# A change to a kernel

A Trainium2 kernel in raw Bass. Each change is traced through the code before it is run; then its result is given, and at the end why.

## The inputs

From the reference program:

~~~python
kernel_name = 'mk_conv_attn_hybrid_d4_conv_nhwc128_2ca581'
~~~

The reference program's inputs, by name, type and shape:

~~~text
x: float32 [4, 48, 48, 128]
L0_conv_in_proj_w: float32 [512, 128]
L0_conv_conv_w: float32 [256, 1, 3, 3]
L0_conv_conv_b: float32 [256]
L0_conv_x_proj_w: float32 [4, 40, 256]
L0_conv_dt_proj_w: float32 [4, 256, 8]
L0_conv_dt_proj_b: float32 [4, 256]
L0_conv_A_logs: float32 [1024, 16]
L0_conv_Ds: float32 [1024]
L0_conv_norm_g: float32 [256]
L0_conv_norm_b: float32 [256]
L0_conv_out_proj_w: float32 [128, 256]
L1_conv_kernel: float32 [3, 3, 128, 128]
L1_conv_bias: float32 [128]
L1_conv_offset_w: float32 [3, 3, 128, 18]
L1_conv_offset_b: float32 [18]
L2_attn_Wq: float32 [128, 128]
L2_attn_bq: float32 [128]
L2_attn_Wk: float32 [128, 128]
L2_attn_bk: float32 [128]
L2_attn_Wv: float32 [128, 128]
L2_attn_bv: float32 [128]
L2_attn_Wo: float32 [128, 128]
L2_attn_bo: float32 [128]
L2_ffn_router_w: float32 [128, 8]
L2_ffn_router_b: float32 [8]
L2_ffn_expert_w: float32 [8, 128, 128]
L2_ffn_expert_b: float32 [8, 128]
L3_attn_Wq: float32 [128, 128]
L3_attn_Wk: float32 [128, 128]
L3_attn_Wv: float32 [128, 128]
L3_ffn_sigma: float32 [16]
L3_ffn_phi: float32 [4096, 16]
L3_ffn_M_u: float32 [4, 3, 128, 128]
L3_ffn_M_phi_plus: float32 [4, 16, 128, 128]
L3_ffn_M_phi_minus: float32 [4, 16, 128, 128]
L3_ffn_log_weights: float32 [4]
L3_ffn_gumbel: float32 [4]
~~~

## The kernel

This version passes the check below. Parts that the changes do not touch are left out, as marked.

~~~python
from contextlib import ExitStack
import numpy as np
import concourse.bass as bass
from concourse import mybir
F32 = mybir.dt.float32
BF16 = mybir.dt.bfloat16
F16 = mybir.dt.float16
I32 = mybir.dt.int32
U32 = mybir.dt.uint32
ALU = mybir.AluOpType
ACT = mybir.ActivationFunctionType
AX = mybir.AxisListType
ds = bass.ds
P = 128
NB, HH, WW, C = 4, 48, 48, 128
L = HH * WW
NT = NB * L
BANK = 512
class Steps:
    def __init__(self, eng, sem, base=0):
        self.eng, self.sem, self.base, self.n = eng, sem, base, 0
    def mark(self, ins):
        ins.then_inc(self.sem, 1)
        self.n += 1
    def wait(self):
        self.eng.wait_ge(self.sem, self.base + self.n)
    def link(self, ins):
        self.mark(ins)
        self.wait()
class Semaphores:
    def __init__(self, nc, ctx, prefix):
        self.nc, self.ctx, self.prefix, self.made = nc, ctx, prefix, []
    def __call__(self, name):
        self.made.append(self.ctx.enter_context(self.nc.semaphore(self.prefix + name)))
        return self.made[-1]
    def clear(self):
        with self.nc.Block() as block:
            @block.gpsimd
            def _(pool):
                for s in self.made:
                    pool.sem_clear(s)
DI, NS, RK, KD = 256, 16, 8, 4
RC = 384
NRC = L // RC
PW = WW + 2
NTE = 5
LB = RC // P
NCH = KD * NRC
NSTEP = NCH * NS
# ... lines 50 to 56 stand in the diff
            return ctx.enter_context(nc.sbuf_tensor("l0_" + name, shape, dt))
        sem = Semaphores(nc, ctx, "l0_")
        ps = w["psum"]
        in_w = sb("in_w", [P, 2 * DI])
        conv_w = sb("conv_w", [P, 2, 9])
        conv_b = sb("conv_b", [P, 2])
        xp_w = sb("xp_w", [P, KD, 2, RK + 2 * NS])
        dtp_w = sb("dtp_w", [64, KD, DI])
        A = sb("A", [P, KD, 2, NS])
        Dk = sb("Dk", [P, KD, 2])
        Dsum = sb("Dsum", [P, 2])
        ng = sb("ng", [P, 2])
        nb = sb("nb", [P, 2])
        out_w = sb("out_w", [P, 2, C])
        ident = sb("ident", [P, P])
        gmat = sb("gmat", [P, P])
        ones_d = sb("ones_d", [P, P])
        diag = sb("diag", [P, 2, NTE, P])
        gnx = sb("gnx", [P, L])
        stats = sb("stats", [P, NRC, 6])
        mv = sb("mv", [P, 2])
        m2 = sb("m2", [P, 2])
        gst = sb("gst", [P, 4])
        xc = sb("xc", [P, 2, L])
        yT = sb("yT", [P, 2, L // P, DI])
        arena = sb("arena", [P, 29688 + 6 * RC])
        def cut(at, n):
            return arena[:, at:at + n]
        xpad = cut(0, 2 * PW * PW).rearrange("p (h y x) -> p h y x", h=2, y=PW)
        sig = cut(2 * PW * PW, 2 * RC).rearrange("p (r l) -> p r l", r=2)
        hbuf = cut(0, NS * RX).rearrange("p (n l) -> p n l", n=NS)
        dtv, dtu = (cut(12384 + 1536 * i, 4 * RC).rearrange("p (r h l) -> p r h l", r=2, h=2) for i in range(2))
        dtuT = cut(15456, 4 * RC).rearrange("p (r t d) -> p r t d", r=2, t=LB)
        soft = cut(16992, 2 * RC).rearrange("p (h l) -> p h l", h=2)
        xT = cut(29688, 6 * RC).rearrange("p (r t d) -> p r t d", r=3, t=LB)
        diagB = cut(19296, 3 * RC).rearrange("p (r t l) -> p r t l", r=3, t=LB)
        decay = cut(20448, NDC * RX).rearrange("p (r l) -> p r l", r=NDC)
        hC = cut(23544, NHC * 2 * RC).rearrange("p (r h l) -> p r h l", r=NHC, h=2)
        Cs = cut(26616, NCS * RC).rearrange("p (r l) -> p r l", r=NCS)
        low = cut(28920, 2 * RC).rearrange("p (r l) -> p r l", r=2)
        BT = sb("BT", [P, 2, LB, NS])
        gate = cut(0, 2 * L).rearrange("p (h l) -> p h l", h=2)
        sq = cut(4608, 4 * RC).rearrange("p (r h l) -> p r h l", r=2, h=2)
        rs = cut(6144, 2 * RC).rearrange("p (r l) -> p r l", r=2)
        xres = cut(6912, L)
        yacc = cut(9216, 2 * L).rearrange("p (h l) -> p h l", h=2)
        s_x, s_a, s_v, s_gm, s_px = (sem(n) for n in ("x_loaded", "act_step", "dve_step", "gn_mean", "xin_made"))
        s_cv, s_cs, s_tap, s_mz = (sem(n) for n in ("conv_made", "conv_summed", "tap_added", "pad_zeroed"))
        scan_sem = Semaphores(nc, ctx, "l0s_")
        s_id, s_rows, s_lo, s_dtp, s_btp, s_bt, s_sf, s_dt, s_du, s_tp, s_tc = (scan_sem(n) for n in (
            "ident_laid", "rows_made", "rows_copied", "dt_projected", "B_turned", "B_copied", "softplus_step", "dt_made",
            "dtu_made", "dtu_turned", "dtu_copied"))
        s_xT, s_dg, s_x2, s_exp, s_scan, s_hc, s_y, s_ye = (scan_sem(n) for n in (
            "input_turned", "B_diagonal", "input_made", "decay_made", "scanned", "hC_made", "y_summed", "y_kept"))
        s_nil, s_cr = scan_sem("nil_columns"), scan_sem("carried")
        s_cw = [scan_sem(f"C_rows_stored_{r}") for r in range(2)]
        s_cl = [scan_sem(f"C_laid_{r}") for r in range(NCS)]
        s_xr, s_st, s_z, s_sg, s_gt, s_mn, s_ce, s_sq, s_vr, s_ln, s_rs, s_sc, s_gy, s_o, s_res = (sem(n) for n in (
            "x_again", "stored", "gate_proj", "gate_sigmoid", "gate_made", "mean", "centred", "squared", "var",
            "log_var", "rstd", "scaled", "gated", "out_made", "residual"))
        s_p1, s_tn, s_td = sem("pe1"), sem("sum_turned"), sem("sum_added")
        s_gs, s_ra = sem("gn_step"), sem("gn_rstd")
        NGS = NRC + 6
        group_ps = ps[:, 6 * BANK:6 * BANK + 2]
        def gn_part(dve, j, i, st):
            if i == 0:
                dve.wait_ge(s_x, 16 * j + 16)
            st.mark(dve.bn_stats(stats[:, i, :], gnx[:, i * RC:(i + 1) * RC]))
        def gn_moments(dve, j, st):
            st.wait()
            dve.tensor_copy(m2[:, 0:1], stats[:, 0, 0:1])
            st.link(dve.bn_aggr(mv[:], stats[:]))
            st.link(dve.tensor_tensor(m2[:, 1:2], mv[:, 0:1], mv[:, 0:1], ALU.mult))
            st.link(dve.tensor_tensor(m2[:, 1:2], m2[:, 1:2], mv[:, 1:2], ALU.add))
            dve.tensor_copy(m2[:, 0:1], mv[:, 0:1]).then_inc(s_gm, 1)
        def gn_variance(dve, j, st):
            dve.wait_ge(s_p1, j + 1)
            st.link(dve.tensor_copy(gst[:, 0:2], group_ps))
            st.link(dve.tensor_tensor(gst[:, 2:3], gst[:, 0:1], gst[:, 0:1], ALU.mult))
            dve.tensor_tensor(gst[:, 3:4], gst[:, 1:2], gst[:, 2:3], ALU.subtract).then_inc(s_gm, 1)
# ... lines 137 to 150 left out
        with nc.Block() as block:
            loads = [(in_w[:], w["in_w"]), (conv_w[:], w["conv_w"]), (conv_b[:], w["conv_b"]), (xp_w[:], w["xp_w"]),
                     (dtp_w[32:33 + RK], w["dtp_w"]), (A[:], w["A_logs"]), (Dk[:], w["Ds"]),
# ... lines 154 to 188 left out
        for b in range(NB):
            with nc.Block() as block:
                NPB = 2 * NRC
                @block.vector
                def _(dve):
                    st = Steps(dve, s_v, b * NPB)
                    def rows(ap):
                        return ap.rearrange("p (y x) -> p y x", y=8)
# ... lines 197 to 201 left out
                    for n in range(NPB):
# ... lines 203 to 206 left out
                        for t in range(NTE, 9):
                            src = xpad[:, h, 8 * c + t // 3:8 * c + t // 3 + 8, t % 3:t % 3 + WW]
                            if t == NTE:
                                ins = dve.tensor_scalar(rows(xs), src, conv_w[:, h, t:t + 1], conv_b[:, h:h + 1], ALU.mult, ALU.add)
                            else:
                                ins = dve.scalar_tensor_tensor(rows(xs), src, conv_w[:, h, t:t + 1], rows(xs), ALU.mult, ALU.add)
                            ins.then_inc(s_tap, 1)
# ... lines 214 to 225 left out
                    act.preload_act_table_set("sigmoid_and_others")
                    act.wait_ge(s_mz, b + 1)
                    for n in range(NPB):
                        h, c = n // NRC, n % NRC
                        act.wait_ge(s_px, b * NPB + n + 1)
                        at.mark(act.activation(xpad[:, h, 1 + 8 * c:9 + 8 * c, 1:1 + WW],
                                               ps[:, BANK * (1 + n % 3):BANK * (1 + n % 3) + RC].rearrange("p (y x) -> p y x", y=8),
                                               ACT.Copy))
                    for n in range(NPB):
                        h, c = n // NRC, n % NRC
                        act.wait_ge(s_cs, b * NPB + n + 1)
                        if n >= 2:
                            act.wait_ge(s_v, b * NPB + n - 1)
                        at.mark(act.activation(sig[:, n % 2, :], xc[:, h, c * RC:(c + 1) * RC], ACT.Sigmoid))
                @block.gpsimd
                def _(pool):
                    pool.memset(xpad[:, :, 0:PW:PW - 1, :], 0.0)
                    pool.memset(xpad[:, :, 1:PW - 1, 0:PW:PW - 1], 0.0).then_inc(s_mz, 1)
                    pool.wait_ge(s_st, (b + 1) * NRC * 16)
                @block.tensor
                def _(pe):
                    pe.wait_ge(s_gs, b * NGS + NGS)
                    for n in range(NPB):
                        h, c = n // NRC, n % NRC
                        if n >= 3:
                            pe.wait_ge(s_a, b * 2 * NPB + n - 2)
                        pe.matmul(ps[:, BANK * (1 + n % 3):BANK * (1 + n % 3) + RC], in_w[:, h * P:(h + 1) * P],
                                  gnx[:, c * RC:(c + 1) * RC], start=True, stop=True).then_inc(s_px, 1)
                    pe.wait_ge(s_a, b * 2 * NPB + NPB)
                    for n in range(NPB):
                        h, c = n // NRC, n % NRC
                        if n >= 4:
                            pe.wait_ge(s_cs, b * NPB + n - 3)
                        for t in range(NTE):
                            mm = pe.matmul(ps[:, BANK * (4 + n % 4):BANK * (4 + n % 4) + RC], diag[:, h, t, :],
                                           xpad[:, h, 8 * c + t // 3:8 * c + t // 3 + 8, t % 3:t % 3 + WW],
                                           start=(t == 0), stop=(t == NTE - 1))
                        mm.then_inc(s_cv, 1)
            with nc.Block() as block:
                def chunk(g):
                    k, j = g // NRC, g % NRC
                    col = (NRC - 1 - j) * RC if k >= 2 else j * RC
                    return k, slice(col, col + RC)
                def inputs(g, h):
                    k, cs = chunk(g)
                    if k % 2 == 0:
                        return xc[:, h, cs]
                    return xc[:, h, :].rearrange("p (y x) -> p x y", y=HH)[:, cs.start // HH:cs.stop // HH, :]
                turned = [s for s in range(NSTEP) if s % NS in TURNED]
                straight = [s for s in range(NSTEP) if s % NS not in TURNED]
                rank = {s: i for own in (turned, straight) for i, s in enumerate(own)}
                ident_ps = ps[:, 6 * BANK:6 * BANK + P]
                work = 7 * BANK
                def delta_ps(g, h):
                    o = work if g else 2 * BANK * h
                    return ps[:, o:o + RC]
                def turned_dtu_ps(g):
                    return work if g else 4 * BANK
                x2_ps = [ps[:, 2 * BANK * r + X2_AT:2 * BANK * r + X2_AT + RX] for r in range(2)]
                def half(h):
                    return slice(2 + h * (RC + 2), 2 + h * (RC + 2) + RC)
                def halves(row):
                    return row[:, 2:2 * RC + 6].rearrange("p (h l) -> p h l", h=2)[:, :, 0:RC]
                y_ps = ps[:, 4 * BANK:4 * BANK + LB * DI].rearrange("p (t d) -> p t d", t=LB)
                @block.sync
                def _(sp):
                    def store_C(g):
                        sp.wait_ge(s_lo, g + 1)
                        if g >= 2:
                            sp.wait_ge(s_hc, NS * (g - 1))
                        sp.dma_start(c_rows[g % 2], low[NS:2 * NS, g % 2, :]).then_inc(s_cw[g % 2], 16)
                    store_C(0)
                    for s in range(NSTEP):
                        g = s // NS
                        if s % NS == 8 and g + 1 < NCH:
                            store_C(g + 1)
                        if s % NS == 0:
                            sp.wait_ge(s_cw[g % 2], 16 * (g // 2 + 1))
                        if s >= NCS:
                            sp.wait_ge(s_hc, s - NCS + 1)
# ... lines 306 to 326 stand in the diff
                            pe.wait_ge(s_lo, g + 1)
                        pe.matmul(delta_ps(g, h), dtp_w[32:33 + RK, g // NRC, h * P:(h + 1) * P], low[32:33 + RK, g % 2, :],
                                  start=True, stop=True).then_inc(s_dtp, 1)
                    def turn_dtu(g, part):
                        if part and g:
# ... lines 332 to 338 stand in the diff
                                mm = pe.transpose(ps[:, o:o + P], dtu[:, g % 2, h, t * P:(t + 1) * P], ident[:])
                        mm.then_inc(s_tp, 1)
                    def make_input(s):
                        n, g = s % NS, s // NS
                        if n == 0:
                            pe.wait_ge(s_tc, 2 * g + 2)
                        if n in TURNED:
                            pe.wait_ge(s_xT, rank[s] + 1)
                        else:
                            pe.wait_ge(s_dg, rank[s] + 1)
                        if s >= 2:
                            pe.wait_ge(s_scan, s - 1)
                        for h in range(2):
                            for t in range(LB):
                                o = 2 * BANK * (s % 2) + X2_AT + half(h).start + t * P
                                if n in TURNED:
                                    mm = pe.transpose(ps[:, o:o + P], xT[:, rank[s] % 3, t, h * P:(h + 1) * P], ident[:])
                                else:
                                    mm = pe.matmul(ps[:, o:o + P], dtuT[:, g % 2, t, h * P:(h + 1) * P], diagB[:, rank[s] % 3, t, :],
                                                   start=True, stop=True)
                        mm.then_inc(s_x2, 1)
                    def sum_states(s):
                        n, g = s % NS, s // NS
                        pe.wait_ge(s_hc, s + 1)
                        if n == 0 and g:
                            pe.wait_ge(s_ye, g)
                        for t in range(LB):
                            for h in range(2):
                                mm = pe.matmul(y_ps[:, t, h * P:(h + 1) * P], hC[:, s % NHC, h, t * P:(t + 1) * P], ident[:],
                                               start=(n == 0 and h == 0 and t % 2 == 0), stop=(n == NS - 1), is_transpose=True,
# ... lines 369 to 382 stand in the diff
                            turn_dtu(g, 1)
                    pe.transpose(ident_ps, ident[:], ident[:]).then_inc(s_id, 1)
                    for slot in range(NS):
# ... lines 386 to 394 stand in the diff
                    for s in range(NSTEP - 3, NSTEP):
                        sum_states(s)
                @block.scalar
                def _(act):
                    act.preload_act_table_set("natural_log_exp_and_others")
                    def copy_rows(g):
                        act.wait_ge(s_rows, g + 1)
                        if g >= 2:
                            act.wait_ge(s_cw[g % 2], 16 * (g // 2))
                        act.activation(low[0:RK + 2 * NS, g % 2, :], ps[0:RK + 2 * NS, work:work + RC], ACT.Copy).then_inc(s_lo, 1)
                    def copy_B(g):
                        act.wait_ge(s_btp, g + 1)
                        act.activation(BT[:, g % 2].rearrange("p t n -> p (t n)"), ps[:, work + RC:work + RC + LB * NS],
                                       ACT.Copy).then_inc(s_bt, 1)
                    def softplus(g, h):
                        n = 2 * g + h
                        act.wait_ge(s_dtp, n + 1)
                        act.activation(soft[:, h, :], delta_ps(g, h), ACT.Abs).then_inc(s_sf, 1)
                        act.wait_ge(s_sf, 3 * n + 1)
                        act.activation(soft[:, h, :], soft[:, h, :], ACT.Exp, scale=-1.0).then_inc(s_sf, 1)
                        act.wait_ge(s_sf, 3 * n + 2)
                        act.activation(soft[:, h, :], soft[:, h, :], ACT.Ln, bias=1.0).then_inc(s_sf, 1)
                    def copy_dtu(g, part):
                        act.wait_ge(s_tp, 2 * g + part + 1)
                        t, m = ((0, 2), (2, 1))[part]
                        o = turned_dtu_ps(g) + (0 if g else t * DI)
                        act.activation(dtuT[:, g % 2, t:t + m, :].rearrange("p t d -> p (t d)"), ps[:, o:o + m * DI],
                                       ACT.Copy).then_inc(s_tc, 1)
                    def turned_input(s):
                        n, g, i = s % NS, s // NS, rank[s]
                        act.wait_ge(s_bt, g + 1)
                        act.wait_ge(s_tc, 2 * g + 2)
                        if i >= 3:
                            act.wait_ge(s_x2, turned[i - 3] + 1)
                        for t in range(LB):
                            ins = act.activation(xT[:, i % 3, t, :], dtuT[:, g % 2, t, :], ACT.Copy, scale=BT[:, g % 2, t, n:n + 1])
                        ins.then_inc(s_xT, 1)
                    def decays(s):
                        n, g = s % NS, s // NS
                        if n == 0:
                            act.wait_ge(s_dt, 2 * g + 2)
                        if s >= NDC:
                            act.wait_ge(s_scan, s - NDC + 1)
                        for h in range(2):
                            act.activation(decay[:, s % NDC, half(h)], dtv[:, g % 2, h, :], ACT.Exp,
                                           scale=A[:, g // NRC, h, n:n + 1]).then_inc(s_exp, 1)
                    def keep_y(g):
                        act.wait_ge(s_y, NS * (g + 1))
# ... lines 443 to 456 stand in the diff
                            copy_dtu(g, 1)
                    copy_rows(0)
                    softplus(0, 0)
                    softplus(0, 1)
                    copy_B(0)
                    decays(0)
                    copy_dtu(0, 0)
                    copy_dtu(0, 1)
                    decays(1)
                    for s in range(4):
                        if s % NS in TURNED:
                            turned_input(s)
                    for s in range(NSTEP):
                        if s + 2 < NSTEP:
                            decays(s + 2)
                        g = s // NS - 1
                        if s % NS == 3 and 0 <= g < 2 * NRC:
                            keep_y(g)
                        if s // NS + 1 < NCH:
                            project(s // NS + 1, s % NS)
                        if s + 4 < NSTEP and (s + 4) % NS in TURNED:
                            turned_input(s + 4)
                @block.vector
                def _(dve):
                    def delta(g, h):
                        n = 2 * g + h
                        dve.wait_ge(s_sf, 3 * n + 3)
                        dve.scalar_tensor_tensor(dtv[:, g % 2, h, :], delta_ps(g, h), 0.0, soft[:, h, :], ALU.max, ALU.add).then_inc(s_dt, 1)
                    def diagonal(s):
                        n, g, i = s % NS, s // NS, rank[s]
                        dve.wait_ge(s_bt, g + 1)
                        if i >= 3:
                            dve.wait_ge(s_x2, straight[i - 3] + 1)
                        dve.tensor_tensor(diagB[:, i % 3], ident_ps.unsqueeze(1).broadcast_to([P, LB, P]),
                                          BT[:, g % 2, :, n:n + 1].broadcast_to([P, LB, P]), ALU.mult).then_inc(s_dg, 1)
                    def open_columns(s, turn):
                        back = turn == 1
                        for h in range(2):
                            o = half(h).stop if back else half(h).start - 2
                            dve.memset(x2_ps[s % 2][:, o:o + 1], 0.0 if back else 1.0)
                            ins = dve.memset(x2_ps[s % 2][:, o + 1:o + 2], 1.0 if back else 0.0)
                        ins.then_inc(s_nil, 1)
                        dve.wait_ge(s_nil, 2 * turn + s % 2 + 1)
                    def scan(s):
                        n, g = s % NS, s // NS
                        run = slice(2 * RC + 5, 1, -1) if g // NRC >= 2 else slice(0, 2 * RC + 4)
                        if s >= NS:
                            dve.wait_ge(s_hc, s - NS + 1)
                        dve.wait_ge(s_exp, 2 * s + 2)
                        dve.wait_ge(s_x2, s + 1)
                        dve.wait_ge(s_cr, s + 1)
                        if s % (NSTEP // 2) < 2:
                            open_columns(s, s // (NSTEP // 2))
                        dve.tensor_tensor_scan(hbuf[:, n, run], decay[:, s % NDC, run],
                                               x2_ps[s % 2][:, run], 0.0, ALU.mult, ALU.add).then_inc(s_scan, 1)
                    def add_y(g):
                        dve.wait_ge(s_y, NS * (g + 1))
                        k, cs = chunk(g)
# ... lines 515 to 523 stand in the diff
                        project(0, slot)
                    for s in range(2):
                        if s % NS not in TURNED:
                            diagonal(s)
                    for s in range(NSTEP):
                        if s + 2 < NSTEP and (s + 2) % NS not in TURNED:
                            diagonal(s + 2)
                        scan(s)
                        if s // NS + 1 < NCH:
                            project(s // NS + 1, s % NS)
                        g = s // NS - 1
                        if s % NS == 2 and g >= 2 * NRC:
                            add_y(g)
# ... lines 537 to 550 stand in the diff
                        n, g = s % NS, s // NS
                        back = g // NRC >= 2
                        zero_at, at = (half(0).stop + 1, half(0).stop) if back else (half(0).start - 2, half(0).start - 1)
                        end = half(0).start if back else half(0).stop - 1
                        if s % (NSTEP // 2) < NDC:
                            pool.memset(pair(decay[:, s % NDC, :], zero_at), 0.0)
                        if g % NRC == 0:
                            ins = pool.memset(pair(decay[:, s % NDC, :], at), 0.0)
# ... lines 559 to 565 stand in the diff
                        pool.wait_ge(s_scan, s + 1)
                        if s + 3 < NSTEP:
                            carry(s + 3)
                        pool.wait_ge(s_cl[s % NCS], 16 * (s // NCS + 1))
                        if s >= NHC:
# ... lines 571 to 578 stand in the diff
                def _(sp):
                    sp.dma_start(xres, x_in[:, ds(b * L, L)]).then_inc(s_xr, 16)
                    sp.wait_ge(s_z, (b + 1) * NRC)
                    sp.dma_start(gnx[:], w["x_next"][:, ds(b * L, L)]).then_inc(s_x, 16)
                    for c in range(NRC):
                        col = b * L + c * RC
                        sp.wait_ge(s_res, b * NRC + c + 1)
                        sp.dma_start(x_out[:, ds(col, RC)], xres[:, c * RC:(c + 1) * RC]).then_inc(s_st, 16)
                mean_ps = [ps[:, BANK * r:BANK * r + RC] for r in range(2)]
                var_ps = [ps[:, BANK * (2 + r):BANK * (2 + r) + RC] for r in range(2)]
                o_ps = [ps[:, BANK * (4 + r):BANK * (4 + r) + RC] for r in range(2)]
                z_ps = [ps[:, 2 * BANK * r:2 * BANK * (r + 1)].rearrange("p (h l) -> p h l", h=2)[:, :, 0:RC] for r in (2, 3)]
                pieces = [(o, h, c) for o in range(2) for h in range(2) for c in range(NRC)]
                NPC = len(pieces)
                t_ps = [ps[:, BANK * r:BANK * r + RC] for r in range(4)]
                i0 = b * NRC
                @block.vector
                def _(dve):
                    for c in range(NRC):
                        for i in range(c * NPC // NRC, (c + 1) * NPC // NRC):
                            o, h, m = pieces[i]
                            cs = slice(m * RC, (m + 1) * RC)
                            dve.wait_ge(s_tn, b * NPC + i + 1)
                            if o == 0:
                                dve.scalar_tensor_tensor(yacc[:, h, cs], xc[:, h, cs], Dsum[:, h:h + 1], t_ps[i % 4], ALU.mult, ALU.add).then_inc(s_td, 1)
                            else:
                                own = yacc[:, h, :].rearrange("p (y x) -> p x y", y=HH)[:, cs.start // HH:cs.stop // HH, :]
                                dve.wait_ge(s_td, b * NPC + (h + 1) * NRC)
                                dve.tensor_tensor(own, own, t_ps[i % 4].rearrange("p (x y) -> p x y", y=HH), ALU.add).then_inc(s_td, 1)
                        cs = slice(c * RC, (c + 1) * RC)
                        dve.wait_ge(s_sg, i0 + c + 1)
                        dve.tensor_tensor(gate[:, :, cs], gate[:, :, cs], z_ps[c % 2], ALU.mult).then_inc(s_gt, 1)
                    def scale(c):
                        cs = slice(c * RC, (c + 1) * RC)
                        dve.wait_ge(s_rs, i0 + c + 1)
                        for h in range(2):
                            dve.scalar_tensor_tensor(yacc[:, h, cs], yacc[:, h, cs], ng[:, h:h + 1], rs[:, c % 2, :], ALU.mult, ALU.mult).then_inc(s_sc, 1)
                        for h in range(2):
                            dve.wait_ge(s_sc, (i0 + c) * 2 + h + 1)
                            dve.scalar_tensor_tensor(yacc[:, h, cs], yacc[:, h, cs], nb[:, h:h + 1], gate[:, h, cs], ALU.add, ALU.mult).then_inc(s_gy, 1)
                    def residual(c):
                        cs = slice(c * RC, (c + 1) * RC)
                        if c == 0:
                            dve.wait_ge(s_xr, 16 * b + 16)
                        dve.wait_ge(s_o, i0 + c + 1)
                        dve.tensor_tensor(xres[:, cs], xres[:, cs], o_ps[c % 2], ALU.add).then_inc(s_res, 1)
                    st = Steps(dve, s_gs, (b + 1) * NGS)
                    for c in range(NRC + 3):
                        if c < NRC:
                            cs = slice(c * RC, (c + 1) * RC)
                            dve.wait_ge(s_mn, i0 + c + 1)
                            dve.tensor_tensor(yacc[:, :, cs], yacc[:, :, cs], mean_ps[c % 2].unsqueeze(1).broadcast_to([P, 2, RC]),
                                              ALU.subtract).then_inc(s_ce, 1)
                        if c < NRC:
                            gn_part(dve, b + 1, c, st)
                        if c == NRC:
                            gn_moments(dve, b + 1, st)
                        if c == NRC + 1:
                            gn_variance(dve, b + 1, st)
                        if 2 <= c <= NRC + 1:
                            scale(c - 2)
                        if c == NRC + 2:
                            gn_scale(dve, b + 1, st)
                        if c >= 3:
                            residual(c - 3)
                @block.scalar
                def _(act):
                    act.preload_act_table_set("sigmoid_and_others")
                    for c in range(NRC):
                        act.wait_ge(s_z, i0 + c + 1)
                        act.activation(gate[:, :, c * RC:(c + 1) * RC], z_ps[c % 2], ACT.Sigmoid).then_inc(s_sg, 1)
                    act.preload_act_table_set("natural_log_exp_and_others")
                    for c in range(NRC + 1):
                        if c < NRC:
                            act.wait_ge(s_ce, i0 + c + 1)
                            if c >= 2:
                                act.wait_ge(s_vr, i0 + c - 1)
                            act.activation(sq[:, c % 2], yacc[:, :, c * RC:(c + 1) * RC], ACT.Square).then_inc(s_sq, 1)
                        if c:
                            d = c - 1
# ... lines 659 to 729 left out
def layers12(nc, x_in, w, wa, wm, tables):
    with ExitStack() as ctx:
# ... lines 732 to 734 left out
        ps = w["psum"]
# ... lines 736 to 744 left out
        gpad = sb("gpad", [P, HH + 2, WW + 2])
# ... lines 746 to 810 left out
        with nc.Block() as block:
            @block.sync
            def _(sp):
# ... lines 814 to 825 left out
                for b in range(NB):
                    for q in range(4):
# ... lines 828 to 831 left out
                        for x, n in ((0, 2 - dx), (50 - dx, 1 + dx)):
                            sp.dma_start(grids[b][2 - dy:2 - dy + HH, x:x + n, q, :],
                                         zero[0:HH, 0:n * C].rearrange("p (x c) -> p x c", x=n)).then_inc(s_zd, 16)
# ... lines 835 to 844 left out
            def _(dve):
# ... lines 846 to 860 left out
                def scale(b):
# ... lines 862 to 866 left out
                    dve.tensor_copy(gpad[:, 1:1 + HH, 1:1 + WW], gx[:].rearrange("p (y x) -> p y x", y=HH)).then_inc(s_gx, 1)
                def add_offsets(b, m):
                    dve.wait_ge(s_po, b * NPR + m + 1)
                    dst = offs[:, m * PR * WW:(m + 1) * PR * WW].rearrange("p (y x) -> p y x", y=PR)
                    for t in range(3):
                        src = prep[32 * t:32 * t + 2 * TAPS, 0:PR * (WW + 2)].rearrange("p (y x) -> p y x", y=PR)[:, :, t:t + WW]
                        if t:
                            dve.wait_ge(s_oc, (b * NPR + m) * 2 + t)
                            ins = dve.tensor_tensor(dst, dst, src, ALU.add)
                        else:
                            ins = dve.tensor_scalar(dst, src, off_b[:, 0:1], None, ALU.add)
                        ins.then_inc(s_oc if t < 2 else s_ao, 1)
# ... lines 879 to 881 left out
                def corners(b):
                    dve.wait_ge(s_ao2, b + 1)
                    sx.link(dve.tensor_scalar(near[:], near[:], -2.0, float(HH), ALU.max, ALU.min))
# ... lines 885 to 896 left out
                def prepare(b, slot):
                    if slot == 0:
                        statistics(b)
                    elif slot == 1:
                        variance(b)
                    elif slot == 2:
                        scale(b)
                    elif 3 <= slot < 3 + NPR:
                        add_offsets(b, slot - 3)
                    elif slot == 11:
                        copy_offsets(b)
                    elif slot == 12:
                        corners(b)
                    elif slot == 13:
# ... lines 911 to 937 left out
                def add_state(j, c):
                    if c == 0:
                        return dve.tensor_copy(kvs[:], state_ps)
                    ins = dve.tensor_tensor(kvs[:], kvs[:], state_ps, ALU.add)
                    if c == NCW - 1:
                        sv.link(ins)
                        dve.tensor_tensor(kvm[:], kvs[:, 0:C], heads[:], ALU.mult)
                        ins = dve.tensor_scalar(ksm[:], heads[:], kvs[:, C:C + 1], None, ALU.mult)
                    return ins
# ... lines 947 to 985 left out
                def take(k):
# ... lines 987 to 1003 left out
                    if j is not None:
# ... lines 1005 to 1029 left out
                        elif 32 <= r < 34:
# ... lines 1031 to 1076 left out
            def _(pe):
                def early(b, slot, n):
# ... lines 1079 to 1083 left out
                    elif 3 <= slot < 3 + NPR:
# ... lines 1085 to 1093 left out
                    elif slot == 3 + NPR:
# ... lines 1095 to 1210 left out
            def _(act):
# ... lines 1212 to 1222 left out
                def prepare(b, slot):
                    if slot == 1:
                        rstd(b)
                    elif 3 <= slot < 3 + NPR:
# ... lines 1227 to 1285 left out
def normalize(nc, ctx, sem, name, ps, src, dst, ones_c, eps, n=NCK, width=BANK):
# ... lines 1287 to 1341 left out
        ps = w["psum"]
# ... lines 1343 to 1485 left out
        ps = w["psum"]
# ... lines 1487 to 1622 left out
def layer3_attention(nc, w):
    with ExitStack() as ctx:
# ... lines 1625 to 1627 left out
        ps = w["psum"]
# ... lines 1629 to 1635 left out
        S = sb("S", [P, 3, L])
# ... lines 1637 to 1689 left out
        with nc.Fori(0, NB) as b:
            with nc.Block() as block:
# ... lines 1692 to 1700 left out
                def _(pe):
                    pe.wait_ge(s_xb, b + 1)
                    for n in range(NPJ):
                        if 4 <= n < 4 + 2 * NRC:
                            pe.wait_ge(s_pl, b * 2 * NRC + n - 3)
                        elif n >= 4:
# ... lines 1707 to 1870 left out
def layer3_spectral(nc, w, f_scr, f_sum, out):
    with ExitStack() as ctx:
# ... lines 1873 to 1875 left out
        ps = w["psum"]
# ... lines 1877 to 2050 left out
        for b in range(NB):
# ... lines 2052 to 2060 left out
            with nc.Block() as block:
# ... lines 2062 to 2083 left out
                def _(pe):
                    for n in range(NXG):
# ... lines 2086 to 2088 left out
                        elif n < 2 * LB + 2:
# ... lines 2090 to 2092 left out
                        elif n == NXG - 1:
# ... lines 2094 to 2112 left out
            with nc.Block() as block:
# ... lines 2114 to 2240 left out
                def _(dve):
                    def mix_step(kk, i, r, step, total):
# ... lines 2243 to 2253 left out
                        for z in range(2):
                            own, weight = Wm[:, r, z, m], mweight[:, ds(kk, 1), z, m:m + 1]
                            if m == 0:
                                ins = dve.tensor_scalar(own, own, weight, None, ALU.mult)
                            else:
                                ins = dve.scalar_tensor_tensor(own, own, weight, Wm[:, r, z, m - 1], ALU.mult, ALU.add)
                            ins.then_inc(s_mm, 1)
# ... lines 2261 to 2449 left out
            nc.psum_tensor("psum", [P, 8 * BANK], F32) as psum:
# ... lines 2451 to 2471 left out
def kernel(**inputs):
# ... lines 2473 to 2475 left out
    arrays = lay_out(inputs)
    arrays["x"] = np.asarray(inputs["x"]).reshape(NT, C).T
# ... lines 2478 to 2490 left out
    return np.ascontiguousarray(got.T).reshape(NB, HH, WW, C)
~~~

## The check

Each version is built for the chip and then run in the instruction-level simulator with its race detector on. The run must end, and the outputs must be finite and agree with the reference within bounds. A version can fail by a data race, a semaphore race, a deadlock, NaN or inf, wrong values, a read of memory that it has not written, or a refusal by the build. The simulator fills memory that was never written with NaN and refuses most reads of bytes that still belong to an earlier tile.

## Change 1, to the kernel above

~~~diff
--- before.py
+++ after.py
@@ -50,7 +50,7 @@
 NCS, NDC, NHC = 6, 4, 4
 RX = 2 * RC + 6
 X2_AT = BANK - RC - 4
-TURNED = (1, 2, 3, 6, 8, 11, 13, 14)
+TURNED = (1, 2, 3, 6, 9, 12, 13, 14)
 def layer0(nc, x_in, w, x_out, c_rows):
     with ExitStack() as ctx:
         def sb(name, shape, dt=F32):
@@ -306,21 +306,22 @@
                         sp.dma_start(Cs[:, s % NCS, :], c_rows[g % 2, s % NS:s % NS + 1, :].broadcast_to([P, RC])).then_inc(s_cl[s % NCS], 16)
                 @block.tensor
                 def _(pe):
-                    def rows(g):
-                        if g:
+                    def rows(g, h):
+                        if h == 0 and g:
                             pe.wait_ge(s_tc, 2 * g)
-                        k = g // NRC
-                        for h in range(2):
-                            mm = pe.matmul(ps[0:RK + 2 * NS, work:work + RC], xp_w[:, k, h, :], inputs(g, h), start=(h == 0), stop=(h == 1))
-                        mm.then_inc(s_rows, 1)
+                        mm = pe.matmul(ps[0:RK + 2 * NS, work:work + RC], xp_w[:, g // NRC, h, :], inputs(g, h), start=(h == 0), stop=(h == 1))
+                        if h == 1:
+                            mm.then_inc(s_rows, 1)
                     def turn_B(g):
-                        if g:
-                            pe.wait_ge(s_dt, 2 * g + 2)
+                        pe.wait_ge(s_lo, g + 1)
+                        pe.wait_ge(s_dtp, 2 * g + 1)
                         for t in range(LB):
                             o = work + RC + t * NS
                             mm = pe.transpose(ps[:, o:o + NS], low[0:NS, g % 2, t * P:(t + 1) * P], ident[0:NS, 0:NS])
                         mm.then_inc(s_btp, 1)
                     def delta(g, h):
+                        if h:
+                            pe.wait_ge(s_btp, g + 1)
                         if h and g:
                             pe.wait_ge(s_dt, 2 * g + 1)
                         else:
@@ -332,7 +333,7 @@
                             pe.wait_ge(s_tc, 2 * g + 1)
                         else:
                             pe.wait_ge(s_bt, g + 1)
-                            pe.wait_ge(s_du, g + 1)
+                            pe.wait_ge(s_du, 2 * g + 2)
                         for t in ((0, 1), (2,))[part]:
                             for h in range(2):
                                 o = turned_dtu_ps(g) + (t % 2 if g else t) * DI + h * P
@@ -369,14 +370,14 @@
                                                skip_group_check=True)
                         mm.then_inc(s_y, 1)
                     def project(g, slot):
-                        if slot == 0:
-                            rows(g)
-                        elif slot == 2:
+                        if slot < 2:
+                            rows(g, slot)
+                        elif slot == 3:
                             delta(g, 0)
-                        elif slot == 5:
+                        elif slot == 4:
+                            turn_B(g)
+                        elif slot == 6:
                             delta(g, 1)
-                        elif slot == 8:
-                            turn_B(g)
                         elif slot == 10:
                             turn_dtu(g, 0)
                         elif slot == 12:
@@ -386,9 +387,11 @@
                         project(0, slot)
                     make_input(0)
                     for s in range(NSTEP):
+                        if s % NS == 2 and s >= 3:
+                            sum_states(s - 3)
                         if s + 1 < NSTEP:
                             make_input(s + 1)
-                        if s >= 3:
+                        if s % NS != 2 and s >= 3:
                             sum_states(s - 3)
                         if s // NS + 1 < NCH:
                             project(s // NS + 1, s % NS)
@@ -443,14 +446,14 @@
                         k, cs = chunk(g)
                         act.activation(yT[:, k, cs.start // P:cs.stop // P, :], y_ps, ACT.Copy).then_inc(s_ye, 1)
                     def project(g, slot):
-                        if slot == 1:
+                        if slot == 2:
                             copy_rows(g)
-                        elif slot == 3:
+                        elif slot == 4:
                             softplus(g, 0)
-                        elif slot == 6:
+                        elif slot == 5:
+                            copy_B(g)
+                        elif slot == 7:
                             softplus(g, 1)
-                        elif slot == 9:
-                            copy_B(g)
                         elif slot == 11:
                             copy_dtu(g, 0)
                         elif slot == 13:
@@ -515,9 +518,9 @@
                         own = yT[:, k - 2, cs.start // P:cs.stop // P, :]
                         dve.tensor_tensor(own, own, y_ps, ALU.add).then_inc(s_ye, 1)
                     def project(g, slot):
-                        if slot == 4:
+                        if slot == 5:
                             delta(g, 0)
-                        elif slot == 7:
+                        elif slot == 8:
                             delta(g, 1)
                     dve.wait_ge(s_id, 1)
                     for slot in range(NS):
@@ -537,14 +540,12 @@
                     add_y(NCH - 1)
                 @block.gpsimd
                 def _(pool):
-                    def delta_u(g):
-                        for h in range(2):
-                            pool.wait_ge(s_dt, 2 * g + h + 1)
-                            out, src = dtu[:, g % 2, h, :], dtv[:, g % 2, h, :]
-                            if g // NRC % 2:
-                                out, src = (a.rearrange("p (x y) -> p x y", y=HH) for a in (out, src))
-                            ins = pool.tensor_tensor(out, src, inputs(g, h), ALU.mult)
-                        ins.then_inc(s_du, 1)
+                    def delta_u(g, h):
+                        pool.wait_ge(s_dt, 2 * g + h + 1)
+                        out, src = dtu[:, g % 2, h, :], dtv[:, g % 2, h, :]
+                        if g // NRC % 2:
+                            out, src = (a.rearrange("p (x y) -> p x y", y=HH) for a in (out, src))
+                        pool.tensor_tensor(out, src, inputs(g, h), ALU.mult).then_inc(s_du, 1)
                     def pair(row, o):
                         return row[:, o:o + RC + 3:RC + 2]
                     def carry(s):
@@ -559,7 +560,8 @@
                         else:
                             ins = pool.tensor_copy(pair(decay[:, s % NDC, :], at), pair(hbuf[:, n, :], end))
                         ins.then_inc(s_cr, 1)
-                    delta_u(0)
+                    for h in range(2):
+                        delta_u(0, h)
                     for s in range(3):
                         carry(s)
                     for s in range(NSTEP):
@@ -571,8 +573,8 @@
                             pool.wait_ge(s_y, s - NHC + 1)
                         pool.tensor_tensor(hC[:, s % NHC], halves(hbuf[:, s % NS, :]), Cs[:, s % NCS, :].unsqueeze(1).broadcast_to([P, 2, RC]),
                                            ALU.mult).then_inc(s_hc, 1)
-                        if s % NS == 7 and s // NS + 1 < NCH:
-                            delta_u(s // NS + 1)
+                        if s % NS in (5, 8) and s // NS + 1 < NCH:
+                            delta_u(s // NS + 1, s % NS // 8)
             scan_sem.clear()
             with nc.Block() as block:
                 @block.sync
~~~

### Trace

1. Hunks in order.
 - `TURNED` becomes (1,2,3,6,9,12,13,14): `rank`, `xT`, `diagB`, `s_xT`, `s_dg`.
 - PE `rows(g, h)`: one matmul per slot into bank 7 columns 0–383, `s_rows`. `turn_B` waits `s_lo`, `s_dtp`; `delta` gains `s_btp` for h=1; `turn_dtu` waits `s_du` at 2g+2.
 - PE `project` slots: rows 0,1; delta0 3; turn_B 4; delta1 6; turn_dtu 10, 12.
 - PE loop: at s%16==2, `sum_states(s-3)` precedes `make_input(s+1)`.
 - ACT slots: copy_rows 2, softplus0 4, copy_B 5, softplus1 7, copy_dtu 11, 13. DVE delta slots 5, 8.
 - Pool: `delta_u(g, h)` at slots 5 and 8, `s_du` once per half.

2. TURNED. Both tuples have 8 members, so `rank` counts stay 8 per chunk. `turned_input(s+4)` and `diagonal(s+2)` use rank and membership only. Turned g=1: 17,18,19,22,25,28,29,30. The ACT wait `s_x2 >= turned[i-3]+1`: for s=30, i-3 is s=25, issued at ACT loop 26; it needs make_input(25), which needs scan 23. For s=17 the ring predecessor is s=12, needing x2=13 at loop 13. For s=19 it is s=14, at loop 15, needing scan 12. ACT ran decays(17) before that, which needs scan(13). All are in the past of work needing nothing newer from ACT. Diagonals: straight 0,4,5,7,8,10,11,15; diagonal(11) at DVE loop 9 waits on straight 7, x2 of 7, already consumed by scan(7). diagonal(10) at loop 8 waits for 5; diagonal(8) at 6 for 4; diagonal(16) at 14 for 10; diagonal(20) at 18 for 11; diagonal(21) at 19 for 15. Each is a scan already done. Closed.

3. PSUM bank 7 for chunk g≥1. `work` = 3584; rows and delta use columns 0–383, turned B columns 384–431, turned dtu columns from 0, up to 512. Sequence on PE: rows h0, h1, delta0, turn_B, delta1, turn_dtu0, turn_dtu1. Access by ACT: copy_rows, Abs0, copy_B, Abs1, copy_dtu0, copy_dtu1. By DVE: delta0, delta1.
 - rows → copy_rows by `s_rows >= g+1`. PE delta0 waits `s_lo >= g+1`.
 - delta0 → Abs0 waits `s_dtp >= 2g+1`.
 - turn_B waits `s_lo >= g+1` and `s_dtp >= 2g+1`. Both are already behind PE's own delta0. Does PE then write bank 7 while ACT's Abs or DVE's max/add reads delta0 in bank 7?

4. Test that question. The old line was `if g: pe.wait_ge(s_dt, 2 * g + 2)`, which kept turn_B behind the last DVE read of delta. The new waits name no `s_sf` and no `s_dt`. Take g=1. PE slot 3 (s=3) issues delta(1,0) into columns 3584–3967, incrementing `s_dtp` to 3. PE then goes to s=4: make_input(5) waits `s_x2`-side things: `s_dg` or `s_xT`, `s_scan >= 3`; sum_states(1) waits `s_hc >= 2`; then turn_B(1) writes columns 3968–4015, the same bank, all 128 partitions.
 ACT at loop s=4: decays(6) waits `s_scan >= 3`, then softplus(1,0): Abs reads 3584–3967 after `s_dtp >= 3`. DVE at loop s=5, after scan(5), does delta(1,0), reading bank 7 after `s_sf`.

5. Can an implicit chain order turn_B after Abs0? make_input(5) is straight: it waits `s_dg` for diagonal(5), issued at DVE loop 3, and `s_scan >= 4` (s=5: s-1=4). scan 4 counts scans 0–3. `sum_states(1)` waits `s_hc >= 2`. Nothing there depends on ACT's loop-4 softplus: ACT's output needed by PE through turn is decays up to scan(3), i.e. decays(3) at ACT loop 1. So turn_B(1) can issue while ACT is at Abs, and surely before DVE's `delta(1, 0)` after scan(5). scan(5) needs only make_input(5), which PE issued before turn_B. Thus PE write and DVE read, or ACT read, are unordered.

6. Are the bytes disjoint, and does the bank matter? Columns 384–431 against 0–383 do not overlap in bytes. The Trainium skill's PSUM page says that any two of TensorE, ScalarE and VectorE on one bank and the same 32-partition quadrant at once raise PSUM_COLLISION, even at disjoint columns, so the guard must be by bank × quadrant. All four quadrants are shared here. Does passing code already leave bank 7 shared without ordering? Old: turn_B waited DVE's `s_dt` 2g+2, so Abs1 and both reads were done. For g=0 old turn_B had no wait, but delta_ps(0,h) lies at banks 0 and 2, leaving bank 7 with only the copied rows, ordered by `s_lo`. So the old code kept the bank exclusive.

7. The other direction: copy_B reads bank 7 after `s_btp`, at ACT loop 5, while DVE delta0 at loop 5 reads bank 7 too. copy_B waits only `s_btp`; DVE delta waits `s_sf`. ACT read against VectorE read is unordered as well. The page lists reads against reads as colliding.
 delta(g,1) waits `s_btp >= g+1`, its own engine, and `s_dt >= 2g+1`. It does not wait `s_bt`, so PE may write columns 0–383 while copy_B reads 384–431. PE reaches slot 6 after `s_dt` 2g+1 from DVE loop 5; ACT copy_B at loop 5 follows decays(7), which needs scan(3). ACT order does not tie copy_B to DVE's delta: `s_sf >= 3n+3` comes before copy_B. Unordered too, though PE's make_input(7) at s=6 is straight and scan(5) suffices. Of ACT's work it needs nothing newer than decays(5), issued at ACT loop 3.

8. Remaining places. Does start=True in turn_B/delta disturb results? rows h0 and h1 with two matmuls elsewhere between them in other banks: accumulation in bank 7 unaffected, since slots 0 and 1 have no other bank-7 write. rows(g,0) waits `s_tc >= 2g`, so copies of g-1 are finished.
 `s_du`: two increments per chunk, wait 2g+2 gives both halves; initial loop issues both. Consecutive increments by one Pool engine are in its own queue. Pool slot 5, `5 // 8` = 0; slot 8 gives 1.
 dtu[g%2] reuse: slot 5 of chunk g-1 overwrites the buffer of g-2, whose turns ended before its first make_input. delta_u(g,1) waits `s_dt >= 2g+2`, from DVE slot 8; Pool at slot 8 waits `s_scan >= s+1`, and DVE delta needs softplus1 at ACT slot 7: no cycle.
 BT[g%2]: copy_B at slot 5 overwrites chunk g-2's values, whose readers ran long before, diagonals through `s_x2` history.

9. sum_states at s%16==2, s≥3: s=18 runs sum_states(15), needing `s_hc >= 16`, before make_input(19). scan(17) needs make_input(17), already issued at s=16; scan 15 is free, so hC(15) arrives: `s_cl` and s_y waits (s-4 states = 12) are met. No cycle. At s=19 sum_states(16) waits `s_ye >= 1`, from keep_y at ACT loop 19; keep_y needs `s_y >= 16`, supplied at PE loop 18. ACT first runs decays(21), needing scan(17), fine. For add_y at DVE s%16==2 after scan(s), it needs `s_y` 16(g+1), which PE now supplies without waiting for scans beyond it. Closed.

10. Weighing. Deadlock, NaN and semaphore counts found no fault. The removed `s_dt` wait leaves bank 7 open to TensorE writing turned B while ScalarE and VectorE read delta0, and to copy_B beside VectorE's read; with turn_B now ahead of delta1, copy_B beside delta1's write is open too, since `delta` does not wait `s_bt`. No printed wait orders these, for every g≥1. The lines forecast an unordered PSUM bank access, reported by the race check in the first chunk's preparation of g=1.

Verdict before the run: it fails with a data race (chance of passing: 20 in 100).

### Result

The version failed with a data race.

~~~text
PsumBankConflict: PSUM bank conflict (core 0): PE WRITE(psum) and the earlier Activation READ(psum) both use PSUM bank 7, partitions 0-31, and nothing orders them: the earlier instruction is Activation instruction #65 and engine PE is only synchronized with Activation instructions through #57.
Prior Instruction I-7740 : ACT Activation wait:S[l0s_dt_projected]>=3 out=[dt.float32@l0_arena_set+16992:[[31992, 128], [1, 384]]] in=[dt.float32@psum_set+3584:[[4096, 128], [1, 384]], 0, 1, 0] func=ActivationFunctionType.Abs  update:S[l0s_softplus_step]++1
Current Instruction I-1432 :  PE Matmult wait:S[l0s_dt_projected]>=3 out=[dt.float32@psum_set+3968:[[4096, 128], [1, 16]]] in=[dt.float32@l0_ident_set:[[128, 16], [1, 16]], dt.float32@l0_arena_set+29304:[[31992, 16], [1, 128]]] start_tensor_calc=True stop_tensor_calc=True is_transpose=True tile_size=(32, 128) tile_position=(0, 0) 
~~~

## Trying a fix

Steps 4 to 6 found it: PE's write at 3968 is `turn_B(1)` (29304 = 28920 + 384), Activation #65, reading 3584, `softplus(1, 0)`'s Abs. For g >= 1, `turn_B` must await `s_dt` 2g+1, which also orders `copy_B`; step 7's `delta(g, 1)` must await `s_bt`.

~~~diff
--- before.py
+++ after.py
@@ -316,4 +316,6 @@
                         pe.wait_ge(s_lo, g + 1)
                         pe.wait_ge(s_dtp, 2 * g + 1)
+                        if g:
+                            pe.wait_ge(s_dt, 2 * g + 1)
                         for t in range(LB):
                             o = work + RC + t * NS
@@ -325,4 +327,5 @@
                         if h and g:
                             pe.wait_ge(s_dt, 2 * g + 1)
+                            pe.wait_ge(s_bt, g + 1)
                         else:
                             pe.wait_ge(s_lo, g + 1)
~~~

Bank 7 passes in turn through delta0, its readers, turned B, `copy_B` and delta1. The new risk is a deadlock. At slot 4, DVE's `scan` of slot 5 needs only `make_input(s + 1)`, already issued; at slot 6, `copy_B` needs only slot 4. Chunk 0 must skip both waits, since `copy_B(0)` follows `softplus(0, 1)`. A second fault hidden by the first stays possible, but no printed line shows one. Chance of passing: 88 in 100.

The patched version passed the check.

The run confirms that the two waits together satisfy the check (not run on a chip). They cure the conflict and keep every slot of the change, but give up `turn_B` beside delta0's readers and delta1 beside `copy_B`; neither was tested alone.

Forecast corrections. "needs only `make_input(s + 1)`": `scan` also awaits `s_hc`, `s_exp` and `s_cr`. "needs only slot 4": `decays(7)` before `copy_B` awaits `s_scan >= 4`. "must skip both waits": only `s_bt` would deadlock chunk 0; `s_dt >= 1` comes from DVE's delta0, which needs nothing that PE issues after `turn_B(0)`.

## Why change 1 failed

The rule is the one the Trainium skill's PSUM page gives: two engines on one bank and quadrant must be ordered, whatever the columns. Before the change, `s_dt >= 2g+2` in `turn_B` protected these lines. `s_dtp` counts PE's own matmul: it says that the bank was written, not that it was read.

The page measured such pairs raising `PSUM_COLLISION`, with mostly wrong data in the colliding reads, so the result on a chip would be at risk whenever the two overlap. Not run here.

The trace in hindsight. Steps 4 and 5 decided it: no wait in `turn_B` names `s_sf` or `s_dt`, and PE's other waits reach only older ACT work.

False: step 4, "`s_scan >= 3`" for make_input(5); `pe.wait_ge(s_scan, s - 1)` gives 4, as step 5 has it. Also false: step 5's limit of decays(3) at ACT loop 1, since the wait `s_lo >= 2` reaches `copy_rows(1)` at ACT loop 2; the `Abs` is the eighth ACT instruction after it, which agrees with #57 and #65. Step 5's "surely before" is too strong, because nothing forces `turn_B` ahead of DVE's delta, and scan(5) needs more than make_input(5): it also waits `s_exp` and `s_cr`. Step 8's "two matmuls" is a miscount, because for g≥1 `make_input` alone issues six transposes between the two `rows` matmuls. None of these changes the finding.

The further pairs of step 7, `copy_B` beside DVE's delta0 read and delta1's write beside `copy_B`, stand in the failing code, but no message reports them. The patched version orders both: `copy_B` follows DVE's delta0 through `turn_B`, and for g≥1 `delta(g, 1)` waits `s_bt`.

The result shows that the checker counts a shared bank with disjoint columns. No step rested on left-out lines.

To carry over. When an access to a PSUM bank is moved, check that every other engine's access to the same bank and quadrant, reads against reads included, is ordered before or after it, by a wait or through a chain of waits, even if the columns are disjoint. A semaphore raised by PE's own matmul does not show that a reader of that matmul's result has finished.
